# A change to a kernel

A Trainium2 kernel in raw Bass. Each change is traced through the code before it is run; then its result is given, and at the end why.

## The inputs

The reference program's inputs, by name, type and shape:

~~~text
L0_attn_a_x: float32 [4, 1024, 512]
L0_attn_a_Wqkv: float32 [512, 1536]
L0_attn_a_bqkv: float32 [1536]
L0_attn_a_Wo: float32 [512, 512]
L0_attn_a_bo: float32 [512]
L0_attn_b_W_in: float32 [5152, 512]
L0_attn_b_conv_w: float32 [4608, 1, 4]
L0_attn_b_conv_b: float32 [4608]
L0_attn_b_z_bias: float32 [512]
L0_attn_b_D: float32 [32]
L0_attn_b_W_out: float32 [512, 512]
L0_ffn_Wr: float32 [512, 8]
L0_ffn_br: float32 [8]
L0_ffn_Wd: float32 [8, 512, 16]
L0_ffn_bd: float32 [8, 16]
L0_ffn_Wu: float32 [8, 16, 512]
L0_ffn_bu: float32 [8, 512]
~~~

## The kernel

This version passes the check below. Parts that the changes do not touch are left out, as marked.

~~~python
from contextlib import ExitStack
import concourse.bass as bass
from concourse import mybir
F32 = mybir.dt.float32
F32R = mybir.dt.float32r
BF16 = mybir.dt.bfloat16
ALU = mybir.AluOpType
ACT = mybir.ActivationFunctionType
AX = mybir.AxisListType
P = 128
NB = 4
L = 1024
D = 512
TT = L // P
HALF = TT // 2
KT = D // P
HB = 512
HEADS, HS = 16, 32
GROUPS = HEADS * HS // P
SCALE = float(HS) ** -0.5
ORDER = [(0, 0), (0, 3), (0, 2), (0, 1), (1, 0), (1, 7), (1, 6), (1, 5), (1, 4), (1, 1), (1, 2), (1, 3)]
UNITS = len(ORDER)
SCORE_BANK = [2, 4, 2] + [4] * 7 + [2, 4]
BANK_FREE = [-1, 0, 1, 2, 4, 5, 6, 7, 8, 9, 3, 10]
AHEAD = {2: (0, 1, 2, 3), 3: (4, 5), 4: (6, 7), 5: (8, 9, 10, 11), 6: (12, 13), 7: (14, 15)}
TURN_AT = 9
PROJECT_AT = (4, 6, 8, 10)
MAX_BANK = [0, 1, 2, 3, 0, 2, 0, 2]
MAX_FREE = [-1, -1, 0, 0, 2, 4, 5, 6]
def span(u):
# ... lines 31 to 36 stand in the diff
ER = E * R
ZC = ER + E
BONUS = 3.0 * (1.0 - 1 / 1250)
NH, NS, HD = 32, 64, 16
PAIRS = NH // 2
CONV_TILES = (D + 2 * NH * NS) // P
Z_TILE = CONV_TILES
A_ROW = (CONV_TILES + KT) * P
TAPS = 4
XZ_BANK = [0, 2, 4, 2, 0, 2, 4, 2]
NC = L // P
EPS = 1e-5
WIN = 256
GRID = 3072.0
STEP = 4
STAIRS = P // STEP
CROWS = STAIRS + 4 + 4 * 2 * NC
SEG_BANK = [6, 7, 7, 4]
class Signal:
    def __init__(self, sem, per):
        self.sem, self.per = sem, per
    def wait(self, eng, n, k):
        eng.wait_ge(self.sem, n * self.per + (k + 1))
class Chain:
    def __init__(self, eng, sem, per, n):
        self.eng, self.sem, self.per, self.n, self.k = eng, sem, per, n, 0
    def done(self, ins):
        self.k += 1
        ins.then_inc(self.sem, 1)
    def wait(self):
        self.eng.wait_ge(self.sem, self.n * self.per + self.k)
    def link(self, ins):
# ... lines 69 to 77 left out
def hybrid_layer(nc, x, Wqkv, bqkv, Wo, bo, W_in, conv_w, conv_b, z_bias, Dskip, W_out,
                 Wr, br, Wd, bd, Wu, bu, out):
    with ExitStack() as ctx:
        def sb(name, shape, dt=F32, at=ctx):
            return at.enter_context(nc.sbuf_tensor(name, shape, dt))
# ... lines 83 to 88 left out
        grid_dram = nc.dram_tensor("grid_t", (CROWS, 2 * L), F32, kind="Internal").ap()
# ... lines 90 to 92 left out
        uh = sb("uh", [P, KT, L], F32R)
        ul = sb("ul", [P, KT, L], F32R)
# ... lines 95 to 109 left out
        after = sb("after", [P, P], F32R)
        onesr = sb("onesr", [P, P], F32R)
        ones = sb("ones", [P, P])
        before = sb("before", [P, E, E])
# ... lines 114 to 116 left out
        bvb = sb("bvb", [P, D])
# ... lines 118 to 133 left out
        ps = ctx.enter_context(nc.psum_tensor("ps", [P, 8, HB], F32))
# ... lines 135 to 148 left out
        s_tick = sem("s_tick")
# ... lines 150 to 166 left out
        ln_lo = signal("ln_lo", TT)
        v_pe = signal("v_pe", TT)
        v_done = signal("v_done", TT)
# ... lines 170 to 176 left out
        pj_lo = signal("pj_lo", 4)
        vg_done = signal("vg_done", 1)
# ... lines 179 to 257 left out
        s_kone = sem("s_kone")
# ... lines 259 to 262 left out
        SIGNALS_OF = {
            "vector": [wout_lo, bcw_lo, ln_var, ln_xh, ln_lo, v_done, w_add, pj_lo, a_max, o_copied, o_rec, z_dve, g_in, g_w, u_add,
                       al_dve, a_dve, cm_dve, cm_low, ed_in, xz_dve, bc_dve, scan, m_dve, y_mid, y_dve, gate],
            "scalar": [wout_hi, wv_hi, qkw_hi, xzw_hi, bcw_hi, ln_hi, pj_hi, m_act, ex, g_exp, t_act, sp_act, dc_act, xz_act, xt_act, bc_act,
                       bt_act, cm_act, ed_act, ds_act, dt_act, seg_act],
            "gpsimd": [wv_lo, qkw_lo, xzw_lo, ln_rstd, vg_done, o_scaled, cp_pool, xd_pool, xp_pool, sel_pool, st_pool],
            "tensor": [ln_tp, v_pe, w_pe, pj, a_pe, m_pe, st_pe, pv, z_pe, t_pe, u_pe, al_pe, dc_pe,
                       xz_pe, xt_pe, bc_pe, bt_pe, cm_pe, ds_pe, dt_pe, seg_pe, g_pe, yb_pe, ya_pe],
        }
        def start(eng, name):
            for s in SIGNALS_OF[name]:
                eng.sem_inc(s.sem, 1)
        def barrier(eng, b):
            eng.sem_inc(s_tick, 1)
            eng.drain().then_inc(s_bar, 1)
            eng.wait_ge(s_bar, b * 5 + 10)
            eng.sem_inc(s_tick, 1)
        def first_barrier(eng):
            eng.drain().then_inc(s_bar, 1)
            eng.wait_ge(s_bar, 5)
            eng.sem_inc(s_tick, 1)
        with ExitStack() as c:
            tiles = sb("tiles", [P, 2, KT, KT * P], at=c)
            arow = sb("arow", [NH, D], at=c)
            afterf = sb("afterf", [P, P], at=c)
            wdf = sb("wdf", [P, KT, ZC], at=c)
            buf = sb("buf", [3 * E, D], at=c)
            bul = sb("bul", [3 * E, D], F32R, at=c)
            grid = sb("grid", [CROWS, 2 * L], at=c)
            stair = sb("stair", [STAIRS, P], at=c)
            rows = X[:, :, :].rearrange("p (a k) d -> p a k d", a=2)
        with ExitStack() as c:
# ... lines 295 to 306 stand in the diff
            mrow = sb("mrow", [2 * TT, P], F32R, at=c)
            OS = sb("OS", [P, HB], at=c)
            rec = sb("rec", [P, HB], at=c)
        with ExitStack() as c:
            zf = sb("zf", [P, TT, ZC], at=c)
            gmx = sb("gmx", [P, TT], at=c)
            ge_ = sb("ge_", [P, TT, E], at=c)
            gex = sb("gex", [P, TT, E], at=c)
            gsum = sb("gsum", [P, TT], at=c)
            gr = sb("gr", [P, TT], at=c)
            gates = sb("gates", [P, TT, E], at=c)
            gt = sb("gt", [P, TT, E, E], at=c)
            gq = sb("gq", [P, TT, E, E], at=c)
            gq2 = sb("gq2", [P, TT, E, E], at=c)
            rank = sb("rank", [P, TT, E], at=c)
            selg = sb("selg", [P, TT, E], at=c)
            wexp = sb("wexp", [P, TT, E], at=c)
            w3 = sb("w3", [P, TT, 3 * E], F32R, at=c)
            hg = sb("hg", [P, TT, ER], at=c)
            hgT = sb("hgT", [P, 2, P], at=c)
            w3T = sb("w3T", [3 * E, 2, P], F32R, at=c)
        with ExitStack() as c:
            with ExitStack() as c2:
                xT = sb("xT", [P, KT, L], at=c2)
                zs = sb("zs", [P, KT, L], at=c2)
            gh = sb("gh", [P, KT, L], F32R, at=c)
            gl = sb("gl", [P, KT, L], F32R, at=c)
            Xtok = sb("Xtok", [P, NC, D], at=c)
            with ExitStack() as c2:
                a_raw = sb("a_raw", [P, NC, NH], at=c2)
                a_abs = sb("a_abs", [P, NC, NH], at=c2)
# ... lines 338 to 343 left out
            with ExitStack() as c2:
                sb("a_room", [P, L], at=c2)
                sb("a_room2", [P, L], at=c2)
# ... lines 347 to 350 left out
            Bt = sb("Bt", [P, 2, L], at=c)
            Ct = sb("Ct", [P, 2, L], at=c)
            BT = sb("BT", [P, NC, P], at=c)
            LM = sb("LM", [P, 4, HB], at=c)
            sg = [sb(f"sg{i}", [CROWS, 2 * L], F32R, at=c) for i in range(2)]
# ... lines 356 to 372 left out
        def stack(eng, hf, which=(0, 1)):
            for hh in range(2):
                j = 2 * hf + hh
                for w in which:
                    for r, part in enumerate(((0, 1, 0), (0, 0, 1))[w]):
                        eng.dma_start((QS, KS)[w][hf][r * HS:(r + 1) * HS, hh, :].bitcast(F32),
                                      EV[w][part][j * HS:(j + 1) * HS, :].bitcast(F32)).then_inc(s_stack[hf][hh], 16)
        @block.sync
        def _(sp):
            def load(dst, src, s=s_load):
                sp.dma_start(dst, src, allow_slow_non_contiguous=True).then_inc(s, 16)
            sp.sem_inc(s_ysave, 64)
# ... lines 385 to 390 left out
            load(bvb[:, :], bqkv[2 * D:3 * D].partition_broadcast(P))
# ... lines 392 to 431 left out
            for t in range(TT):
                sp.sem_inc(s_out[t], 16)
            with sp.Fori(0, NB) as b:
# ... lines 435 to 438 left out
                sp.sem_inc(s_tick, 1)
                sp.dma_start(wo[:, :, :], Wo.rearrange("(k p) n -> p k n", p=P)).then_inc(s_wo, 16)
                def maxima(g, hf):
                    m_act.wait(sp, b * 8 + g * 2 + hf, 1)
                    sp.dma_start(QS[hf][STACK:STACK + 1, :, :].bitcast(F32), mrow[:, :].bitcast(F32)).then_inc(s_mrow[hf], 16)
                pj_lo.wait(sp, b * 4, 2)
                stack(sp, 0, (0,))
                maxima(0, 0)
                for last in (False, True):
                    with (sp.Fori(0, GROUPS - 1) if not last else ExitStack()) as i:
                        g = GROUPS - 1 if last else i
                        if not last:
                            pj.wait(sp, b * 4 + g, 4)
                            sp.sem_inc(s_tick, 1)
# ... lines 453 to 456 left out
                        if not last:
                            pj_lo.wait(sp, b * 4 + g + 1, 4)
# ... lines 459 to 467 left out
                def store_decays():
                    cm_low.wait(sp, b, 1)
                    for c4 in range(4):
                        for h in range(2):
                            rows_ = slice(c4 * NH + h * PAIRS, c4 * NH + (h + 1) * PAIRS)
# ... lines 473 to 475 left out
                    for c4 in range(4):
                        for h in range(2):
                            rows_ = slice(c4 * NH + h * PAIRS, c4 * NH + (h + 1) * PAIRS)
# ... lines 479 to 522 left out
                def save_y(j, q):
                    if q == 0:
                        gate.wait(sp, b, m_)
                        sp.sem_inc(s_tick, 1)
# ... lines 527 to 530 left out
                for last in (False, True):
                    with (sp.Fori(0, KT - 1) if not last else ExitStack()) as i:
                        m_ = KT - 1 if last else i
                        for q in range(4):
                            j = m_ * 4 + q
                            if not last:
                                bcw_lo.wait(sp, b * PAIRS + j + 2, 1)
                                sp.sem_inc(s_tick, 1)
# ... lines 539 to 551 left out
                sp.sem_inc(s_tick, 1)
# ... lines 553 to 562 left out
        def _(pe):
            start(pe, "tensor")
            pe.sem_inc(s_pre_pe, KT + 1)
            pe.wait_ge(s_const, 2)
            with pe.Fori(0, 5) as i:
                for par in range(2):
                    n = i * 2 + par
                    pe.wait_ge(s_pre_in[par], i * 16 + 16)
                    pe.wait_ge(s_pre_ca, n * 2 + 1)
                    pe.wait_ge(s_pre_cd, n * 2 + 1)
                    for r in range(KT):
                        for k in range(KT):
                            t = pe.transpose(ps[:, par * KT + r, k * P:(k + 1) * P],
                                             rows[:, par, r, k * P:(k + 1) * P], ident[:, :])
                        t.then_inc(s_pre_pe, 1)
            pe.wait_ge(s_pre_in[0], 16 * 6)
            pe.wait_ge(s_pre_ca, 10 * 2 + 3)
            pe.wait_ge(s_pre_cd, 10 * 2 + 3)
            for k in range(KT):
                for r in range(KT):
                    t = pe.transpose(ps[:, k, r * P:(r + 1) * P], rows[:, 0, r, k * P:(k + 1) * P], ident[:, :])
                t.then_inc(s_pre_tr, 1)
            pe.wait_ge(s_load, 16 * LOADS)
            for k in range(KT):
                t = pe.transpose(ps[:, 4, k * NH:(k + 1) * NH], arow[:, k * P:(k + 1) * P], ident[0:NH, 0:NH])
            t.then_inc(s_pre_tr, 1)
            first_barrier(pe)
            def three(dst, hi_l, lo_l, hi_r, lo_r, first, last):
                pe.matmul(dst, hi_l, hi_r, start=first, stop=False)
                pe.matmul(dst, hi_l, lo_r, start=False, stop=False)
                return pe.matmul(dst, lo_l, hi_r, start=False, stop=last)
            def turn(n, t):
                ln_xh.wait(pe, n, t + 1)
                if t >= 2:
                    ln_lo.wait(pe, n, t - 1)
# ... lines 598 to 608 stand in the diff
                def logits(t, tok):
                    if t >= 2:
                        z_dve.wait(pe, f, t - 1)
                    for k in range(KT):
                        i = three(ps[:, 2 + t % 2, 0:WIN], uh[:, k, tok], ul[:, k, tok],
                                  wdr[:, k, 0:WIN], wdr[:, k, ZC:ZC + WIN], k == 0, k == KT - 1)
                    i.then_inc(z_pe.sem, 1)
                by_tile(n, logits)
                for t in range(TT + 1):
                    if t < TT:
                        if t % HALF == 0:
                            g_w.wait(pe, f, t // HALF + 1)
                        if t >= 2:
                            t_act.wait(pe, f, t - 1)
                        pe.transpose(ps[:, t % 2, 0:P], hg[:, t, :], ident[:, :])
                        pe.transpose(ps[0:3 * E, t % 2, P:2 * P], w3[:, t, :].bitcast(F32), ident[:, :]).then_inc(t_pe.sem, 1)
                    if t >= 1:
                        q = t - 1
                        t_act.wait(pe, f, q + 1)
                        if q >= 4:
                            u_add.wait(pe, f, q - 3)
                        pe.matmul(ps[:, 4 + q % 4, :], hgT[:, q % 2, :], wu[:, :], start=True, stop=False)
                        pe.matmul(ps[:, 4 + q % 4, :], w3T[:, q % 2, :], bu3[:, :], start=False, stop=True).then_inc(u_pe.sem, 1)
            def row_product(product, n, ready_before, ready):
                def part(t, k):
                    return product(ps[:, t % 4, :], k, t * P, k == 0, k == KT - 1)
                ready_before()
                for t in range(4):
                    for k in range(KT - 1):
                        part(t, k)
                ready()
                for t in range(4):
                    part(t, KT - 1).then_inc(w_pe.sem, 1)
                for t in range(4, TT):
                    w_add.wait(pe, n, t - 3)
                    for k in range(KT):
                        i = part(t, k)
                    i.then_inc(w_pe.sem, 1)
                w_add.wait(pe, n, TT - 2)
            with pe.Fori(0, NB) as b:
# ... lines 649 to 661 stand in the diff
                        qkw_lo.wait(pe, b * 4 + g, 1)
                    elif not first:
                        pj_lo.wait(pe, b * 4 + g, ch)
                    cols = slice(c * HB, (c + 1) * HB)
                    for k in range(KT):
                        i = three(ps[:, 4 + ch if first else 7, :], win[:, 0, w, 0, k, :], win[:, 0, w, 1, k, :],
                                  uh[:, k, cols], ul[:, k, cols], k == 0, k == KT - 1)
                    i.then_inc(pj.sem, 1)
                def scores_a(p, slot, occ, t16):
                    hh, t = t16 // TT, t16 % TT
                    if t == 0:
                        pe.wait_ge(s_stack[slot][hh], occ * 96 + 96)
                    free = MAX_FREE[t] + hh * TT
                    if free > 0:
                        a_max.wait(pe, p, free)
                    b0 = MAX_BANK[t]
                    n = (t + 1) * P
                    for c in range(0, n, HB):
                        m = min(HB, n - c)
                        diag = c + m == n
                        i = pe.matmul(ps[:, b0 + c // HB, 0:m], QS[slot][0:STACK, hh, t * P:(t + 1) * P],
                                      KS[slot][0:STACK, hh, c:c + m], start=True, stop=not diag)
                        if diag:
                            i = pe.matmul(ps[:, b0 + c // HB, m - P:m], identb[:, :], mask_ts[:, :], start=False, stop=True)
                    i.then_inc(a_pe.sem, 1)
                def turn_maxima(p):
                    a_max.wait(pe, p, 16)
                    pe.transpose(ps[0:2 * TT, 0, 0:P], mneg[:, :, :].rearrange("p h t -> p (h t)"), ident[:, :]).then_inc(m_pe.sem, 1)
                def scores_b(p, slot, occ, u):
# ... lines 691 to 696 stand in the diff
                        i = pe.matmul(ps[:, SCORE_BANK[u] + hh, 0:n], KS[slot][:, hh, s * P:(s + 1) * P],
                                      QS[slot][:, hh, t0:t0 + n], start=True, stop=not diag)
                        if diag:
                            i = pe.matmul(ps[:, SCORE_BANK[u] + hh, 0:P], identb[:, :], mask_st[:, :], start=False, stop=True)
                    i.then_inc(st_pe.sem, 1)
                def weigh(p, hf, u):
                    c, s, t0, n = span(u)
                    at = t0 - c * HB
                    ex.wait(pe, p, u + 1)
                    if s == 0:
                        o_copied.wait(pe, p, c)
                    last = u == UNITS - 1 or ORDER[u + 1][0] != c
                    for hh in range(2):
                        h = (2 * hf + hh) * HS
                        o, r = hf * 64 + hh * HS, (1 - hf) * 64 + hh * HS
                        pe.matmul(ps[o:o + HS, 6, at:at + n], VG[:, s, h:h + HS],
                                  PR[:, u % 2, hh, 0:n], start=(s == 0), stop=last)
# ... lines 714 to 725 stand in the diff
                        g = GROUPS - 1 if last else i_
                        for hf in range(2):
                            p = b * 8 + g * 2 + hf
                            occ = b * 4 + g
                            ahead = not (last and hf)
                            for u in range(UNITS):
                                if u == TURN_AT and ahead:
                                    turn_maxima(p + 1)
                                if u < UNITS - 1:
                                    scores_b(p, hf, occ, u + 1)
                                elif ahead:
                                    scores_b(p + 1, 1 - hf, occ + hf, 0)
                                if u == 0:
                                    vg_done.wait(pe, p, 1)
                                weigh(p, hf, u)
                                if ahead:
                                    for t16 in AHEAD.get(u, ()):
                                        if t16 == 2:
                                            ex.wait(pe, p, 3)
                                        scores_a(p + 1, 1 - hf, occ + hf, t16)
                                if hf == 0 and not last and u in PROJECT_AT:
                                    project(g + 1, PROJECT_AT.index(u))
                pe.wait_ge(s_wo, b * 16 + 16)
                row_product(lambda dst, k, t0, first, end:
                            pe.matmul(dst, OT[:, k, t0:t0 + P], wo[:, k, :], start=first, stop=end),
                            b * 2, lambda: o_scaled.wait(pe, b * 8 + 5, 2), lambda: o_scaled.wait(pe, b * 8 + 7, 2))
                experts(b * 4 + 1, b * 2)
                def quarter(c):
                    return slice((c % 4) * 32, (c % 4 + 1) * 32), slice((c // 4) * P, (c // 4 + 1) * P)
                def decay_logits(t, tok):
                    if t >= 2:
                        al_dve.wait(pe, b, t - 1)
                    for k in range(KT):
                        i = three(ps[:, 2 + t % 2, 0:WIN], uh[:, k, tok], ul[:, k, tok],
                                  waw[:, k, 0:WIN], waw[:, k, NH:NH + WIN], k == 0, k == KT - 1)
                    i.then_inc(al_pe.sem, 1)
                by_tile(b * 4 + 2, decay_logits)
# ... lines 763 to 788 left out
                for t in range(2 * KT):
# ... lines 790 to 794 left out
                    for c in range(2):
                        for k in range(KT):
                            i = three(ps[:, XZ_BANK[t] + c, :], win[:, t % 2, 0, 0, k, :], win[:, t % 2, 0, 1, k, :],
                                      uh[:, k, c * HB:(c + 1) * HB], ul[:, k, c * HB:(c + 1) * HB], k == 0, k == KT - 1)
# ... lines 799 to 804 left out
                def project_half(n, occ, par, w, c, first=False):
# ... lines 806 to 809 left out
                    for k in range(KT):
                        i = three(ps[:, 2 * w + c, :], win[:, par, w, 0, k, :], win[:, par, w, 1, k, :],
                                  uh[:, k, c * HB:(c + 1) * HB], ul[:, k, c * HB:(c + 1) * HB],
# ... lines 813 to 815 left out
                def mix(n, par, ahead, occ):
# ... lines 817 to 819 left out
                    def segment(q):
# ... lines 821 to 828 left out
                        at = (q % 2) * L + (q // 2) * HB
                        pe.matmul(ps[:, SEG_BANK[q], :], sl[par][:, :], sg[par][:, at:at + HB],
                                  start=True, stop=True).then_inc(seg_pe.sem, 1)
                    def inner(half):
# ... lines 833 to 837 left out
                        for k in range(4):
                            tok = slice((half * 4 + k) * P, (half * 4 + k + 1) * P)
                            for h in range(2):
                                hs = slice(h * NS, (h + 1) * NS)
                                i = pe.matmul(ps[:, 5 + h, k * P:(k + 1) * P], Bt[hs, par, tok], Ct[hs, par, tok],
# ... lines 843 to 891 left out
                pe.sem_inc(s_tick, 1)
# ... lines 893 to 899 left out
                row_product(lambda dst, k, t0, first, end:
                            three(dst, gh[:, k, t0:t0 + P], gl[:, k, t0:t0 + P], woh[:, k, :], wol[:, k, :], first, end),
# ... lines 902 to 905 left out
        def _(act):
            start(act, "scalar")
            act.sem_inc(s_pre_ca, 3)
            with act.Fori(0, 5) as i:
                for par in range(2):
                    n = i * 2 + par
                    act.wait_ge(s_pre_out[par], i * 16)
                    for r in range(2):
                        act.wait_ge(s_pre_pe, n * KT + (KT + 1 + r + 1))
                        act.copy(tiles[:, par, r, :], ps[:, par * KT + r, :]).then_inc(s_pre_ca, 1)
# ... lines 916 to 924 left out
            def turn(n):
                for t in range(TT):
                    ln_tp.wait(act, n, t + 1)
                    act.copy(uh[:, :, t * P:(t + 1) * P],
                             ps[:, t % 2, :].rearrange("p (k n) -> p k n", k=KT)).then_inc(ln_hi.sem, 1)
            def experts(n, f):
                def exponentials(h):
                    hs = slice(h * HALF, (h + 1) * HALF)
# ... lines 933 to 954 left out
            with act.Fori(0, NB) as b:
                act.wait_ge(s_wv, b * 16 + 16)
                for k in range(KT):
                    act.copy(wv[:, 0, k, :], wv_raw[:, 1, k, :]).then_inc(wv_hi.sem, 1)
                group_hi(b * 4)
                turn(b * 4)
                def project_hi(g, ch, first):
# ... lines 962 to 967 left out
                    act.sem_inc(s_tick, 1)
# ... lines 969 to 978 left out
                pj_lo.wait(act, b * 4, 4)
# ... lines 980 to 1092 left out
        def _(dve):
            start(dve, "vector")
            dve.sem_inc(s_pre_cd, 3)
            with dve.Fori(0, 5) as i_:
                for par in range(2):
                    n = i_ * 2 + par
                    dve.wait_ge(s_pre_out[par], i_ * 16)
                    for r in range(2, KT):
                        dve.wait_ge(s_pre_pe, n * KT + (KT + 1 + r + 1))
                        dve.tensor_copy(tiles[:, par, r, :], ps[:, par * KT + r, :]).then_inc(s_pre_cd, 1)
# ... lines 1103 to 1106 left out
            dve.tensor_scalar(bz[:, ER:ZC], bz[:, ER:ZC], BONUS, None, ALU.add)
# ... lines 1108 to 1113 left out
            def tile_stats(n, t):
                dve.bn_stats(stats[:, t, :], X[:, t, :]).then_inc(s_stats, 1)
                if t % HALF == HALF - 1:
                    h = t // HALF
                    dve.wait_ge(s_stats, n * TT + (t + 1))
                    dve.sem_inc(s_tick, 1)
                    for q in range(h * HALF, (h + 1) * HALF):
# ... lines 1121 to 1123 left out
                    dve.tensor_scalar(veps[:, h * HALF:(h + 1) * HALF],
                                      mv[:, h * HALF:(h + 1) * HALF, 1:2].rearrange("p t o -> p (t o)"),
                                      EPS, None, ALU.add).then_inc(ln_var.sem, 1)
            def lo(n, t):
                ln_hi.wait(dve, n, t + 1)
                tok = slice(t * P, (t + 1) * P)
                dve.tensor_tensor(ul[:, :, tok], ps[:, t % 2, :].rearrange("p (k n) -> p k n", k=KT),
                                  uh[:, :, tok].bitcast(F32), ALU.subtract).then_inc(ln_lo.sem, 1)
            def center(n, t):
                if t % HALF == 0:
                    ln_rstd.wait(dve, n, t // HALF + 1)
# ... lines 1135 to 1141 left out
            def by_tile(n, take, last_added=None):
                for t in range(TT):
                    if 1 <= t < TT - 1:
                        center(n, t + 1)
                    lo(n, t)
                    if t == 0 and last_added is not None:
                        last_added()
                        tile_stats(n, TT - 1)
                    if t >= 1:
                        take(t - 1)
            def add_tiles(n, product, added, bank, stats_of):
                for t in range(TT):
                    product.wait(dve, n, t + 1)
                    dve.tensor_tensor(X[:, t, :], ps[:, bank + t % 4, :], X[:, t, :], ALU.add).then_inc(added.sem, 1)
                    if stats_of is not None and t >= 1:
                        added.wait(dve, n, t)
                        tile_stats(stats_of, t - 1)
                        if t == HALF + 1:
                            first_tiles(stats_of)
            def experts(n, f, stats_of, last_added):
                ch = Chain(dve, s_gates, 26, f)
                def logits(t):
                    z_pe.wait(dve, f, t + 1)
                    dve.tensor_tensor(zf[:, t, :], ps[:, 2 + t % 2, 0:ZC], bz[:, :], ALU.add).then_inc(z_dve.sem, 1)
                def gate_weights(h):
                    ts = slice(h * HALF, (h + 1) * HALF)
                    z_dve.wait(dve, f, (h + 1) * HALF)
# ... lines 1169 to 1172 left out
                    ch.link(dve.tensor_reduce(gsum[:, ts], gex[:, ts, :], AX.X, ALU.add))
# ... lines 1174 to 1176 left out
                    ch.link(dve.scalar_tensor_tensor(gq[:, ts, :, :], gt[:, ts, :, :], 0.0, bc(before[:, :, :], 1, HALF), ALU.is_ge, ALU.mult))
                    ch.link(dve.scalar_tensor_tensor(gq2[:, ts, :, :], gt[:, ts, :, :], 0.0, gq[:, ts, :, :], ALU.is_gt, ALU.max))
                    ch.link(dve.tensor_reduce(rank[:, ts, :], gq2[:, ts, :, :], AX.X, ALU.add))
                    ch.link(dve.scalar_tensor_tensor(selg[:, ts, :], rank[:, ts, :], 2.0, gates[:, ts, :], ALU.is_lt, ALU.mult))
                    ch.link(dve.tensor_reduce(gsum[:, ts], selg[:, ts, :], AX.X, ALU.add))
                    ch.link(dve.reciprocal(gr[:, ts], gsum[:, ts]))
                    ch.link(dve.tensor_tensor(wexp[:, ts, :], selg[:, ts, :], bc(gr[:, ts], 2, E), ALU.mult))
                    dve.tensor_copy(w3[:, ts, 2 * E:3 * E], wexp[:, ts, :])
                    ch.link(dve.tensor_copy(w3[:, ts, 0:E], wexp[:, ts, :]))
                    dve.tensor_tensor(w3[:, ts, E:2 * E], wexp[:, ts, :], w3[:, ts, 0:E].bitcast(F32), ALU.subtract)
                    for t in range(h * HALF, (h + 1) * HALF):
                        i = dve.scalar_tensor_tensor(hg[:, t, :].rearrange("p (e r) -> p e r", e=E),
                                                     zf[:, t, 0:ER].rearrange("p (e r) -> p e r", e=E), 0.0,
                                                     bc(wexp[:, t, :], 2, R), ALU.max, ALU.mult)
                    i.then_inc(g_w.sem, 1)
                by_tile(n, lambda t: logits(t) if t < TT - 2 else None, last_added)
                gate_weights(0)
                logits(TT - 2)
                logits(TT - 1)
                gate_weights(1)
                ch.end()
                add_tiles(f, u_pe, u_add, 4, stats_of)
            def wide(bank):
                return ps[:, bank:bank + 2, :].rearrange("p a c -> p (a c)")
            def pair_lo(n, par):
                bcw_hi.wait(dve, n, 1)
                dve.tensor_tensor(win[:, par, :, 1], raw[:, par], win[:, par, :, 0].bitcast(F32),
                                  ALU.subtract).then_inc(bcw_lo.sem, 1)
            with dve.Fori(0, NB) as b:
                for par in range(2):
                    dve.wait_ge(s_pre_out[par], 5 * 16)
                def loaded_stats(t):
                    dve.wait_ge(s_x[t], b * 16 + 16)
                    tile_stats(b * 4, t)
# ... lines 1211 to 1224 stand in the diff
                    pj_hi.wait(dve, b * 4 + g, ch + 1)
                    dve.scalar_tensor_tensor(EV[w][1][:, cols], ps[:, 4 + ch if first else 7, :],
                                             bqk[:, w * GROUPS:w * GROUPS + 1] if first else bqk[:, bass.ds(g + w * GROUPS, 1)],
                                             EV[w][0][:, cols].bitcast(F32), ALU.add, ALU.subtract).then_inc(pj_lo.sem, 1)
                def maximum(p, t16):
                    hh, t = t16 // TT, t16 % TT
                    a_pe.wait(dve, p, t16 + 1)
                    b0 = MAX_BANK[t]
                    dve.tensor_reduce(mneg[:, hh, t:t + 1], wide(b0)[:, 0:(t + 1) * P], AX.X, ALU.max, negate=True).then_inc(a_max.sem, 1)
                def take(p, c):
                    pv.wait(dve, p, 4 if c == 0 else 12)
                    o_scaled.wait(dve, p, c)
                    dve.tensor_copy(OS[:, :], ps[:, 6, :]).then_inc(o_copied.sem, 1)
                def invert(p, hf, c, q, parts):
                    if q == 0:
                        o_copied.wait(dve, p, c + 1)
                    cols = slice(q * HB // parts, (q + 1) * HB // parts)
                    i = dve.reciprocal(rec[hf * 64:(hf + 1) * 64, cols], OS[(1 - hf) * 64:(2 - hf) * 64, cols])
                    if q == parts - 1:
                        i.then_inc(o_rec.sem, 1)
# ... lines 1245 to 1250 stand in the diff
                        g = GROUPS - 1 if last else i_
                        for hf in range(2):
                            p = b * 8 + g * 2 + hf
                            for u in range(UNITS):
                                if u == 3:
                                    take(p, 0)
                                if not (last and hf):
                                    for t16 in AHEAD.get(u, ()):
                                        maximum(p + 1, t16)
                                if hf == 0 and not last and u in PROJECT_AT:
                                    project_lo(g + 1, PROJECT_AT.index(u), False)
                                if u in (8, 9):
                                    invert(p, hf, 0, u - 8, 2)
                            take(p, 1)
                            invert(p, hf, 1, 0, 1)
                dve.wait_ge(s_bias, b + 1)
                add_tiles(b * 2, w_pe, w_add, 0, b * 4 + 1)
                experts(b * 4 + 1, b * 2, b * 4 + 2, lambda: w_add.wait(dve, b * 2, TT))
                def decay_logit(t):
                    al_pe.wait(dve, b, t + 1)
                    dve.tensor_copy(a_raw[:, t, :], ps[:, 2 + t % 2, 0:NH]).then_inc(al_dve.sem, 1)
                by_tile(b * 4 + 2, decay_logit, lambda: u_add.wait(dve, b * 2, TT))
                decay_logit(TT - 1)
                sp_act.wait(dve, b, 3)
                dve.tensor_scalar(a_raw[:, :, :], a_raw[:, :, :], 0.0, -1.0, ALU.max, ALU.mult).then_inc(s_ma, 1)
                dve.wait_ge(s_ma, b * 3 + 1)
                dve.tensor_tensor(a_f[:, :, :], a_raw[:, :, :], a_abs[:, :, :], ALU.subtract).then_inc(s_ma, 1)
                dve.wait_ge(s_ma, b * 3 + 2)
                dve.tensor_copy(ah[:, :, :], a_f[:, :, :]).then_inc(s_ma, 1)
                dve.wait_ge(s_ma, b * 3 + 3)
                dve.tensor_tensor(al[:, :, :], a_f[:, :, :], ah[:, :, :].bitcast(F32), ALU.subtract).then_inc(a_dve.sem, 1)
                def by_pair(a):
                    return a[:, :, :].rearrange("p c (j h) -> p c h j", h=2)
                dve.tensor_scalar(a_up[:, :, :], a_f[:, :, :], GRID, None, ALU.add).then_inc(s_grain, 1)
                dve.wait_ge(s_grain, b * 2 + 1)
                dve.tensor_scalar(a_1[:, :, :, :], by_pair(a_up), -GRID, None, ALU.add).then_inc(s_grain, 1)
                dve.wait_ge(s_grain, b * 2 + 2)
                dve.tensor_tensor(a_2[:, :, :, :], by_pair(a_f), a_1[:, :, :, :], ALU.subtract).then_inc(cm_dve.sem, 1)
                def taps(dst, src, par_of, ticks, sig):
                    for k in range(1, TAPS):
                        i = dve.scalar_tensor_tensor(dst[:, k:L], src[:, 0:L - k], par_of(TAPS - 1 - k),
                                                     dst[:, k:L], ALU.mult, ALU.add)
# ... lines 1293 to 1295 left out
                def low_sums():
# ... lines 1297 to 1299 left out
                    dve.tensor_tensor(edx[:, :], ps[:, 7, 0:2 * P], cum2[:, :], ALU.add).then_inc(ed_in.sem, 1)
                ch = Chain(dve, s_xzc, 12, b)
                for t in range(2 * KT):
# ... lines 1303 to 1308 left out
                    else:
                        ch.link(dve.reciprocal(etmp2, etmp))
                        dve.scalar_tensor_tensor(zs[:, m, :], wide(XZ_BANK[t]), zb[:, m:m + 1], etmp2,
                                                 ALU.add, ALU.mult).then_inc(xz_dve.sem, 1)
                ch.end()
                def conv_tap(n, par, w, k):
# ... lines 1315 to 1319 left out
                    dve.scalar_tensor_tensor(dst[:, par, k:L], wide(2 * w)[:, 0:L - k], cpt[:, par, w, at:at + 1],
                                             dst[:, par, k:L], ALU.mult, ALU.add).then_inc(
# ... lines 1322 to 1325 left out
                def mix(n, par, occ, ahead, later):
# ... lines 1327 to 1336 left out
                    dve.tensor_tensor_scan(Sc[:, :, :].rearrange("p q c -> p (q c)"), E0[:, :, :, :].rearrange("p h q c -> p (h q c)"),
                                           dT[:, :, :].rearrange("p q c -> p (q c)"), 0.0, ALU.mult, ALU.add).then_inc(scan.sem, 1)
# ... lines 1339 to 1353 left out
                    dve.tensor_tensor(y1f, ps[:, 7, 0:2 * P], y1f, ALU.add).then_inc(y_dve.sem, 1)
# ... lines 1355 to 1360 left out
                def gate_tile(m, n):
                    dve.wait_ge(s_ysave, n * 64 + 128)
                    one = slice(m, m + 1) if isinstance(m, int) else bass.ds(m, 1)
# ... lines 1364 to 1367 left out
                    dve.scalar_tensor_tensor(xm, xm, dsk[:, one], yt, ALU.mult, ALU.add).then_inc(s_gate, 1)
# ... lines 1369 to 1371 left out
                    dve.sem_inc(s_tick, 1)
# ... lines 1373 to 1389 left out
        def _(pool):
# ... lines 1391 to 1393 left out
            for dst, value in fills:
                a = dst[tuple(slice(None) for _ in dst.shape)]
                if dst is onesr:
                    a = a.bitcast(F32)
                pool.memset(a, value).then_inc(s_mask, 1)
# ... lines 1399 to 1427 left out
                select(blocks, [[-1, 2 * NC], [0, P]], 1, -(STAIRS + 2 + 2 * NC * i + 2 * (i // 2)), ALU.not_equal, -1.0).then_inc(s_grid_pool, 1)
            pool.wait_ge(s_grid_pool, 5)
            select(grid[0:STAIRS, :].rearrange("p (k b f) -> p k b f", b=STAIRS, f=STEP), [[0, 2 * NC], [1, STAIRS], [0, STEP]], -1, 0,
                   ALU.not_equal, 1.0).then_inc(s_grid_pool, 1)
            with pool.Fori(0, 5) as i:
                for par in range(2):
                    n = i * 2 + par
                    pool.wait_ge(s_pre_ca, n * 2 + 5)
                    pool.wait_ge(s_pre_cd, n * 2 + 5)
                    pool.dma_start(in_dram[bass.ds(n * KT, KT)].rearrange("t p f -> p t f"),
                                   tiles[:, par]).then_inc(s_pre_out[par], 16)
            first_barrier(pool)
            def until(sig, n, k):
                sig.wait(pool, n, k)
                pool.sem_inc(s_tick, 1)
            def inverse_roots(n):
                for h in range(2):
                    until(ln_var, n, h + 1)
                    hs = slice(h * HALF, (h + 1) * HALF)
                    pool.tensor_tensor(rstd[:, hs], veps[:, hs], halfs[:, hs], ALU.pow).then_inc(ln_rstd.sem, 1)
            def lo_in_place(hi, lo, raw):
                return pool.tensor_tensor(lo, raw, hi.bitcast(F32), ALU.subtract)
            def group_lo(n):
                until(qkw_hi, n, 1)
                lo_in_place(win[:, 0, :, 0], win[:, 0, :, 1], win_raw[:, 0, :, 1]).then_inc(qkw_lo.sem, 1)
            with pool.Fori(0, NB) as b:
                for k in range(KT):
                    until(wv_hi, b, k + 1)
                    i = lo_in_place(wv[:, 0, k, :], wv[:, 1, k, :], wv_raw[:, 1, k, :])
                i.then_inc(wv_lo.sem, 1)
                inverse_roots(b * 4)
# ... lines 1459 to 1467 stand in the diff
                                     V[:, :, at:at + 64] if isinstance(g, int) else V[:, :, bass.ds(at, 64)]
                                     ).then_inc(vg_done.sem, 1)
# ... lines 1470 to 1475 stand in the diff
                pool.wait_ge(s_bias, b + 1)
                pool.sem_inc(s_tick, 1)
                for last in (False, True):
                    with (pool.Fori(0, GROUPS - 1) if not last else ExitStack()) as i_:
                        g = GROUPS - 1 if last else i_
                        for hf in range(2):
                            p = b * 8 + g * 2 + hf
                            if hf == 0 and not last:
                                group_lo(b * 4 + g + 1)
                                until(qkw_lo, b * 4 + g + 1, 1)
                            for c in range(2):
                                until(o_rec, p, c + 1)
                                dst = OT[hf * 64:(hf + 1) * 64, g, c * HB:(c + 1) * HB] if last else \
                                    OT[hf * 64:(hf + 1) * 64, bass.ds(g, 1), c * HB:(c + 1) * HB].rearrange("p a t -> p (a t)")
                                pool.tensor_tensor(dst, OS[hf * 64:(hf + 1) * 64, :], rec[hf * 64:(hf + 1) * 64, :], ALU.mult).then_inc(o_scaled.sem, 1)
                                until(o_scaled, p, c + 1)
                            if not last:
                                values(g + 1, hf)
                                until(vg_done, p + 2, 1)
                inverse_roots(b * 4 + 1)
                inverse_roots(b * 4 + 2)
                for t in range(2 * KT):
                    until(xzw_hi, b, t + 1)
                    lo_in_place(win[:, t % 2, 0, 0], win[:, t % 2, 0, 1], win_raw[:, t % 2, 0, 1]).then_inc(xzw_lo.sem, 1)
                until(bcw_hi, b * PAIRS, 1)
                lo_in_place(win[:, 0, :, 0], win[:, 0, :, 1], raw[:, 0]).then_inc(bcw_lo.sem, 1)
                pool.memset(XP[:, :, :, :, :], 0.0)
                pool.memset(SB_[:, :, :, :], 0.0)
                until(dc_act, b, 1)
                pool.memset(etot[:, 0, :], 0.0).then_inc(s_zero, 1)
                pool.wait_ge(s_zero, b + 1)
                pool.sem_inc(s_tick, 1)
# ... lines 1508 to 1511 left out
                def mix(n, j, par):
                    two = bass.ds(j * 2, 2)
                    until(ds_pe, n, 0)
                    pool.tensor_tensor(xd[:, :, :, :], Xtok[:, :, bass.ds(j * 2 * HD, 2 * HD)].rearrange("p c (h q) -> p c h q", h=2),
                                       bc(dec[:, :, two], 3, HD), ALU.mult).then_inc(xd_pool.sem, 1)
                    def keep(q):
                        until(seg_act, n, q + 1)
# ... lines 1519 to 1521 left out
                    until(ya_pe, n, 0)
# ... lines 1523 to 1527 left out
                    until(scan, n, 1)
# ... lines 1529 to 1535 left out
                until(xt_act, b, KT)
                for last in (False, True):
                    with (pool.Fori(0, PAIRS // 2 - 1) if not last else ExitStack()) as i_:
                        j2 = PAIRS // 2 - 1 if last else i_
                        for par in range(2):
                            j = j2 * 2 + par
                            n = b * PAIRS + j
                            if not (last and par):
                                if par or last:
                                    until(bc_dve, n, 0)
# ... lines 1546 to 1552 left out
def kernel(**inputs):
# ... lines 1554 to 1559 left out
    for name in _INS:
        a = _np.ascontiguousarray(inputs[name])
        arrays[f"in_{name}_dram"] = a
        args.append(nc.dram_tensor(f"in_{name}_dram", a.shape, _mybir.dt.from_np(a.dtype), kind="ExternalInput").ap())
    out = nc.dram_tensor("out_dram", (NB, L, D), _mybir.dt.float32, kind="ExternalOutput").ap()
# ... lines 1565 to 1567 left out
~~~

## The check

Each version is built for the chip and then run in the instruction-level simulator with its race detector on. The run must end, and the outputs must be finite and agree with the reference within bounds. A version can fail by a data race, a semaphore race, a deadlock, NaN or inf, wrong values, a read of memory that it has not written, or a refusal by the build. The simulator fills memory that was never written with NaN and refuses most reads of bytes that still belong to an earlier tile. The race detector takes semaphore waits and drains, with what follows from them, as order. Queue order serves between TensorE's matmuls and transposes, except in the row-tile case below; on another engine it does not order a compute instruction's write after an earlier compute instruction's read, whatever the distance. It also counts as data races, when nothing orders them, two engines on one PSUM bank and 32-partition quadrant, reads included; two matmuls from different row tiles of one tiling mode into one bank and quadrant; and two Pool instructions in which different Q7 cores both read or both write the same 16 partitions, the cores being counted from each operand's start partition. A wait on an engine's compute instruction covers its earlier compute instructions. Most reads of SBUF or PSUM bytes last written under another tensor's name are refused, padding included.

## Change 1, to the kernel above

~~~diff
--- before.py
+++ after.py
@@ -31,6 +31,8 @@
     c, s = ORDER[u]
     t0 = max(c * HB, s * P)
     return c, s, t0, (c + 1) * HB - t0
+EARLY = HALF
+BETWEEN = {0: (4, 5), 4: (6,), 8: (7,)}
 NEG = -1.0e30
 STACK = 3 * HS
 E, R = 8, 16
@@ -295,12 +297,15 @@
             V = sb("V", [P, TT, D], at=c)
             VG = sb("VG", [P, TT, P], at=c)
             OT = sb("OT", [P, GROUPS, L], at=c)
+            def head_rows(i):
+                return [sb(f"{name}{i}", [STACK + 1, 2, L], F32R, at=c) for name in ("QS", "KS")]
+            rows_of = [head_rows(0)]
             with ExitStack() as c2:
                 wv_raw = sb("wv_raw", [P, 2, KT, D], at=c2)
             with ExitStack() as c2:
                 wv = sb("wv", [P, 2, KT, D], F32R, at=c2)
-            QS = [sb(f"QS{i}", [STACK + 1, 2, L], F32R, at=c) for i in range(2)]
-            KS = [sb(f"KS{i}", [STACK + 1, 2, L], F32R, at=c) for i in range(2)]
+            rows_of.append(head_rows(1))
+            QS, KS = ([rows_of[i][w] for i in range(2)] for w in range(2))
             EV = [[sb(f"EV{w}{i}", [P, L], F32R, at=c) for i in range(2)] for w in range(2)]
             PR = sb("PR", [P, 2, 2, HB], at=c)
             mneg = sb("mneg", [P, 2, TT], at=c)
@@ -598,11 +603,11 @@
                 for k in range(KT):
                     i = pe.transpose(ps[:, t % 2, k * P:(k + 1) * P], xh[:, t % 2, k * P:(k + 1) * P], ident[:, :])
                 i.then_inc(ln_tp.sem, 1)
-            def by_tile(n, product):
+            def by_tile(n, product, tiles=TT):
                 for t in range(TT + 1):
                     if t < TT:
                         turn(n, t)
-                    if t >= 1:
+                    if 1 <= t <= tiles:
                         ln_lo.wait(pe, n, t)
                         product(t - 1, slice((t - 1) * P, t * P))
             def experts(n, f):
@@ -649,13 +654,17 @@
                 def values(t, tok):
                     if t == 0:
                         wv_lo.wait(pe, b, 1)
-                    if t >= 2:
+                    if 2 <= t < EARLY:
                         v_done.wait(pe, b, t - 1)
                     for k in range(KT):
-                        i = three(ps[:, 2 + t % 2, :], uh[:, k, tok], ul[:, k, tok], wv[:, 0, k, :], wv[:, 1, k, :],
+                        i = three(ps[:, 2 + t % 2 if t < EARLY else t, :], uh[:, k, tok], ul[:, k, tok], wv[:, 0, k, :], wv[:, 1, k, :],
                                   k == 0, k == KT - 1)
                     i.then_inc(v_pe.sem, 1)
-                by_tile(b * 4, values)
+                by_tile(b * 4, values, EARLY)
+                def late_values(t16):
+                    for t in BETWEEN.get(t16, ()):
+                        pj_lo.wait(pe, b * 4, t - 3)
+                        values(t, slice(t * P, (t + 1) * P))
                 def project(g, ch, first=False):
                     w, c = ch // 2, ch % 2
                     if ch == 0:
@@ -691,6 +700,8 @@
                     c, s, t0, n = span(u)
                     if u == 0:
                         pe.wait_ge(s_mrow[slot], occ * 16 + 16)
+                        if slot == 1:
+                            pe.wait_ge(s_kone, b * 2 + 2)
                     ex.wait(pe, p, BANK_FREE[u])
                     diag = s * P >= c * HB
                     for hh in range(2):
@@ -714,12 +725,15 @@
                         i = pe.matmul(ps[r:r + HS, 6, at:at + n], ones[:, 0:HS],
                                       PR[:, u % 2, hh, 0:n], start=(s == 0), stop=last)
                     i.then_inc(pv.sem, 1)
+                ln_lo.wait(pe, b * 4, TT)
                 for ch in range(4):
                     project(0, ch, True)
                 for t16 in range(16):
+                    late_values(t16)
                     scores_a(b * 8, 0, b * 4, t16)
                 turn_maxima(b * 8)
-                pe.wait_ge(s_kone, b * 2 + 2)
+                pe.wait_ge(s_kone, b * 2 + 1)
+                v_done.wait(pe, b, TT)
                 scores_b(b * 8, 0, b * 4, 0)
                 for last in (False, True):
                     with (pe.Fori(0, GROUPS - 1) if not last else ExitStack()) as i_:
@@ -1211,14 +1225,16 @@
                 for t in range(HALF + 1):
                     loaded_stats(t)
                 def value(t):
+                    v_pe.wait(dve, b, t + 1)
+                    dve.tensor_tensor(V[:, t, :], ps[:, 2 + t % 2 if t < EARLY else t, :], bvb[:, :], ALU.add).then_inc(v_done.sem, 1)
+                def early(t):
                     if t < 2:
                         loaded_stats(t + 6)
-                    v_pe.wait(dve, b, t + 1)
-                    dve.tensor_tensor(V[:, t, :], ps[:, 2 + t % 2, :], bvb[:, :], ALU.add).then_inc(v_done.sem, 1)
+                    if t < EARLY:
+                        value(t)
                 first_tiles(b * 4)
                 loaded_stats(HALF + 1)
-                by_tile(b * 4, value)
-                value(TT - 1)
+                by_tile(b * 4, early)
                 def project_lo(g, ch, first):
                     w, c = ch // 2, ch % 2
                     cols = slice(c * HB, (c + 1) * HB)
@@ -1245,6 +1261,8 @@
                 for k in range(4):
                     project_lo(0, k, True)
                 for t16 in range(16):
+                    for t in BETWEEN.get(t16, ()):
+                        value(t)
                     maximum(b * 8, t16)
                 for last in (False, True):
                     with (dve.Fori(0, GROUPS - 1) if not last else ExitStack()) as i_:
@@ -1459,9 +1477,8 @@
                 until(ln_rstd, b * 4, 2)
                 group_lo(b * 4)
                 until(qkw_lo, b * 4, 1)
-                for i in range(2):
-                    pool.memset(KS[i][STACK:STACK + 1, :, :].bitcast(F32), 1.0).then_inc(s_kone, 1)
-                pool.wait_ge(s_kone, b * 2 + 2)
+                pool.memset(KS[0][STACK:STACK + 1, :, :].bitcast(F32), 1.0).then_inc(s_kone, 1)
+                pool.wait_ge(s_kone, b * 2 + 1)
                 def values(g, hf):
                     at = g * P + hf * 64
                     pool.tensor_copy(VG[:, :, hf * 64:(hf + 1) * 64],
@@ -1470,6 +1487,7 @@
                 until(v_done, b, TT)
                 for hf in range(2):
                     values(0, hf)
+                pool.memset(KS[1][STACK:STACK + 1, :, :].bitcast(F32), 1.0).then_inc(s_kone, 1)
                 for t in range(TT):
                     i = pool.tensor_tensor(X[:, t, :], X[:, t, :], bob[:, :], ALU.add)
                 i.then_inc(s_bias, 1)
~~~

### Trace

**Step 1. The hunks.**
- H1: adds `EARLY = 4` and `BETWEEN = {0: (4, 5), 4: (6,), 8: (7,)}`.
- H2: `QS0`, `KS0` are allocated before `wv_raw`/`wv`; `QS1`, `KS1` after them.
- H3: PE `by_tile` runs `product` only for `1 <= t <= tiles`.
- H4: PE `values` uses bank `2 + t % 2` for t<4 and bank t (4 to 7) later, with no `v_done` wait for t≥4; `late_values` waits `pj_lo` k = t−3.
- H5: `scores_b` waits `s_kone >= b*2+2` for slot 1.
- H6: PE waits `ln_lo` TT before `project`, interleaves `late_values` with `scores_a`, waits `s_kone >= b*2+1` and `v_done` TT.
- H7, H8: DVE `value` is split; tiles 4 to 7 move into the `maximum` loop.
- H9, H10: the `KS[0]` memset stays; the `KS[1]` memset moves after `values(0, hf)`.

**Step 2. Layout.** `wv_raw` and `wv` are 2·4·512·4 = 16384 bytes a partition, and each `c2` closes at once, so the next tensors reuse those bytes. `QS` and `KS` are 2·1024·4 = 8192 bytes each. Before the change `QS0`+`KS0` lay on `wv`; now `QS1`+`KS1` do. The total is unchanged at 32 KiB for this stretch. `wv` is now read by the PE until `values(7)` at t16=8, so every write to `QS1`/`KS1` must follow that matmul.

**Step 3. Writers of slot 0.** `stack(sp, 0, (0,))` after `pj_lo.wait(sp, b * 4, 2)`, and the `KS[0]` memset, now land on bytes apart from `wv`. Their earlier readers, the previous batch's scores among them, are ahead of the barriers. Nothing collides.

**Step 4. The `KS[1]` memset.** It follows `until(v_done, b, TT)`. With the initial increment from `start`, that wait asks for b·8+9, the eighth `value`. `value(7)` waits `v_pe` k=8, the last matmul reading `wv`. The Trainium skill, "PSUM — Partial Sum Buffer", states that matmuls start and complete in program order, so all `wv` reads are done. Closed by `until(v_done, b, TT)`.

**Step 5. The slot 1 stack DMAs.** For g=0, `scores_a(p + 1, 1, ...)` waits `s_stack[1][hh] >= 96`, so some engine issues `stack(eng, 1)`. The printed sync code has only `stack(sp, 0, (0,))`, then `maxima(0, 0)`, which waits `m_act`. `m_act` follows `m_pe`, posted by `turn_maxima(b * 8)`, which is queued after `values(7)` on the PE. A slot 1 stack placed after `maxima(0, 0)` on sync is therefore ordered after the last `wv` read. ScalarE has `pj_lo.wait(act, b * 4, 4)`; a slot 1 stack directly behind it would overwrite `wv` while `values(4..7)` still read it. The deciding lines (453 to 467, 969 to 1092) are left out. The split by `which` fits Q of slot 0 on sync and K of slot 0 on ScalarE, but this is not shown.

**Step 6. The `mrow` row of `QS[1]`.** `maxima(0, 1)` waits `m_act` for p=1, later still than the case in step 5. It cannot meet a `wv` read.

**Step 7. PSUM banks 4 to 7 before the late values.** `project(0, ch, True)` writes bank 4+ch, and `project_lo` reads it after `pj_hi.wait(dve, ..., ch + 1)`, posting `pj_lo`. `values(4)` waits `pj_lo` k=1, that is ch 0, bank 4. t=5 waits k=2 (bank 5), t=6 k=3 (bank 6), t=7 k=4 (bank 7). Each wait covers the DVE read and, through `pj_hi`, the ScalarE read of the same bank. The indices match.

**Step 8. Banks in use alongside.** `scores_a` uses `MAX_BANK = [0,1,2,3,0,2,0,2]`, plus one bank for t≥4: at most bank 3. So the late values in 4 to 7 meet no score. Does `scores_a` at t16=2,3 overwrite banks 2,3 before DVE has read `value(2)`, `value(3)`? `free` is 0 there, so no `a_max` wait. The PE has waited `ln_lo` k=8, posted by `lo(n, 7)`. DVE order: `take(2)` after `lo(3)`, `take(3)` after `lo(4)`, both ahead of `lo(7)`; a wait on a compute instruction covers the engine's earlier compute instructions. Banks 0,1, last read by `lo(6)`, `lo(7)` and the ScalarE copies behind `ln_hi`, are freed by the same wait.

**Step 9. Removed waits.** The old `by_tile` waited `ln_lo` for t=5..8. `project` and the late values read `uh`, `ul` up to tile 7. The new `ln_lo.wait(pe, b * 4, TT)` stands before both and replaces them. `turn` keeps its own `ln_lo` wait for banks 0,1.

**Step 10. Banks 4 to 7 afterwards.** `scores_b` u=0 writes banks 2,3; u=1 writes 4,5; `weigh` writes 6; `project(g+1)` writes 7. All follow `v_done.wait(pe, b, TT)`, so DVE has read banks 4 to 7. The late `value` reads on DVE meet no ScalarE read: ScalarE's `project_hi` reads precede them by step 7, and its exponentials follow `scores_b`.

**Step 11. Counts and cycles.** `v_pe` and `v_done` still count 8 a batch, in order 0..7. PE: values 4, 5, scores 0..3, values 6, scores 4..7, values 7, scores 8..15. DVE: value 4, 5, maximum 0..3, value 6, and so on, the same order. `scores_a` t16=4 waits `a_max` k=2, t16=8 has `free` = −1+8 = 7, t16=9 likewise 7; these maxima need no later score and, of the late values, at most `value(4)` to `value(6)`. `late_values(0)` needs `pj_lo` 1 and 2, which need only the projections. `loaded_stats(6)`, `(7)` still run at take 0 and 1. On Pool, `group_lo` comes before `until(v_done, ...)`, so `project(0)` is not blocked. No cycle forms.

**Step 12. `s_kone`.** Batch b posts b·2+1 from `KS[0]` and b·2+2 from `KS[1]`. The two increments are separated by `pool.wait_ge(s_kone, b * 2 + 1)`, so each value has one source. Is `b` right inside `scores_b`? The slot 1 calls for unit 0 are `scores_b(p + 1, 1, occ, 0)` at hf=0, u=11, always within batch b; for b=3 the wait is 8. The memset depends only on `v_done`, so it arrives. Later groups repeat a wait already met.

**Step 13. Pool neighbours of the new memset.** It writes partition 96 of `KS1`, one partition, while the preceding `tensor_copy` instructions write all partitions of `VG` and the following adds write `X`, with no wait between. Counted from its start partition the memset is core 0, while partitions 96 to 111 belong to core 6 in the neighbours. The Trainium skill, "GPSIMD Engine Reference", warns that consecutive Pool instructions are no barrier between cores, for data one core wrote and another reads; here the bytes are disjoint. The check, however, counts two Pool instructions in which different cores both write the same 16 partitions, and its wording asks for no shared bytes. Before the change the memsets were fenced: `until(qkw_lo, b * 4, 1)` before, `pool.wait_ge(s_kone, b * 2 + 2)` after. The `KS[0]` memset keeps that fence. The `KS[1]` memset has neither: `values(0, 1)` precedes it unwaited, and `X[:, 0, :]` follows it unwaited; the next wait is `s_bias`.

**Step 14. Weighing.** PSUM reuse, counts and cycles close. The slot 1 stack is undecided by printed lines. The certain finding is step 13: core 0 of the memset and core 6 of the `VG` copy write partitions 96 to 111 with no order between them, in batch 0 on every schedule. The forecast is a data race on Pool.

Verdict before the run: it fails with a data race (chance of passing: 30 in 100).

### Result

The version failed with a data race.

~~~text
RaceCondition: Serialization hazard (Pool instruction with Q7 core 6 writing SBUF partitions 96-111 then Pool instruction with Q7 core 0 writing SBUF partitions 96-111): the earlier instruction is Pool instruction #61 and engine Pool is only synchronized with Pool instructions through #59 when the current instruction issues; two Q7 cores both reading, or both writing, the same 16 SBUF partitions at the same time can corrupt data and hang the Pool engine (seen on trn2 hardware). Make the Pool engine wait for the earlier instruction's completion before it issues the current one.
Earlier instruction:
I-7306 :  PL TensorCopy out=[dt.float32@VG_set+64:[[1024, 128], [128, 8], [1, 64]]] in=[dt.float32@V_set+64:[[4096, 128], [512, 8], [1, 64]]]  update:S[vg_done]++1
Current instruction:
I-7307 :  PL Memset out=[dt.float32@KS1_set+196608:[[2048, 1], [1, 2048]]] mode=Const constant=1065353216  update:S[s_kone]++1
~~~

## Trying a fix

Step 13 found this fault. I-7306, Pool instruction #61, is `values(0, 1)`: its `VG` offset 64 is hf=1, and core 6 writes partitions 96-111. I-7307 is the `KS[1]` memset on core 0. The Pool engine is synchronized only through #59. The `X` adds behind the memset need a second wait.

~~~diff
--- before.py
+++ after.py
@@ -1488,5 +1488,8 @@
                 for hf in range(2):
                     values(0, hf)
+                until(vg_done, b * 8 + 1, 1)
                 pool.memset(KS[1][STACK:STACK + 1, :, :].bitcast(F32), 1.0).then_inc(s_kone, 1)
+                pool.wait_ge(s_kone, b * 2 + 2)
+                pool.sem_inc(s_tick, 1)
                 for t in range(TT):
                     i = pool.tensor_tensor(X[:, t, :], X[:, t, :], bob[:, :], ALU.add)
~~~

`vg_done` starts at 1 and gains 8 a batch, so the second copy brings it to b·8+3, which `until(vg_done, b * 8 + 1, 1)` asks for. The wait for `s_kone` at b·2+2 fences the memset from the `X` adds. Both waits need only earlier Pool work, so no cycle arises. The main risk is the unprinted slot 1 stack of step 5, which could still overwrite `wv` while the late values read it. Chance of passing: 77 in 100.

The patched version passed the check.

The run confirms that both waits together let the version pass; the patched version was not run on a chip. The patch cures the fault with completion waits and leaves the late values and new layout intact. Pool gives up possible overlap of the memset with the second `VG` copy and the first `X` adds. No run tested the second wait alone, and no printed line shows another such place.

## Why change 1 failed

The rule comes from the check: with cores counted from each operand's start partition, two Pool instructions whose different Q7 cores write the same 16 partitions need an order between them, and shared bytes are not required. Before the change, `until(qkw_lo, b * 4, 1)` stood ahead of both `KS` memsets and `pool.wait_ge(s_kone, b * 2 + 2)` behind them.

This kernel was not run on a chip. The message reports that such accesses can corrupt data and hang the Pool engine, as seen on trn2.

The trace in hindsight. Step 13 decided it, with the right pair, cores and partitions. Its second pair, the memset before the `X` adds, is fenced in the patched version, but the failed run did not report it.

Step 2 is false in "Before the change `QS0`+`KS0` lay on `wv`": the old order was `QS0`, `QS1`, `KS0`, `KS1`, so the first 16384 bytes were `QS0`+`QS1`.

Step 2 assumed how freed bytes are reused. Steps 3, 5, 6, 7 and 10 rested on left-out lines: the barriers, the slot 1 stack, `m_act`, the body of ScalarE's `project_hi` and its exponentials. The patched version alters only Pool lines and passed the check, so the doubt in step 5, a slot 1 stack overwriting `wv`, raised no race in the simulator.

To carry over. When a Pool instruction is moved next to others, count the cores from the start partition of each operand. Where different cores would both read, or both write, the same 16 partitions, the two instructions need an order between them, such as a completion wait, even where the tensors are disjoint. The waits that fenced it at its old place do not move with it.
